# A change to a kernel

A Trainium2 kernel in raw Bass for eight cores. Each change is traced through the code before it is run; then its result is given, and at the end why.

## The inputs

From the reference program:

~~~python
kernel_name = 'mk_hybrid_d1_jaxref_r4_1393a5'
~~~

The reference program's inputs, by name, type and shape, before any split over the cores:

~~~text
L0_attn_a_hidden_states: float32 [16, 1024, 256]
L0_attn_a_Wq: float32 [256, 256]
L0_attn_a_bq: float32 [256]
L0_attn_a_Wk: float32 [256, 256]
L0_attn_a_bk: float32 [256]
L0_attn_a_Wv: float32 [256, 256]
L0_attn_a_bv: float32 [256]
L0_attn_a_Wo: float32 [256, 256]
L0_attn_a_bo: float32 [256]
L0_attn_a_gru_const: float32 [1, 16, 1, 1]
L0_attn_a_gru_W: float32 [8, 16]
L0_attn_a_gru_b: float32 [8]
L0_attn_a_rel_embed: float32 [80, 16]
L0_attn_b_Wqa: float32 [256, 64]
L0_attn_b_Wqb: float32 [64, 256]
L0_attn_b_Wkva: float32 [256, 32]
L0_attn_b_Wkvb: float32 [32, 128]
L0_attn_b_Wout: float32 [256, 256]
L0_attn_b_bout: float32 [256]
L0_ffn_rhs: float32 [256, 256]
~~~

## The kernel

This version passes the check below. Parts that the changes do not touch are left out, as marked.

~~~python
from contextlib import ExitStack
import numpy as np
import concourse.bass as bass
from concourse import mybir
ALU = mybir.AluOpType
ACT = mybir.ActivationFunctionType
F32 = mybir.dt.float32
BF16 = mybir.dt.bfloat16
AX_X = mybir.AxisListType.X
CORES = 8
P = 128
N = 1024
E = 256
H = 16
D = 16
NT = N // P
KE = E // P
# ... lines 18 to 23 stand in the diff
SATURATED = 179
BEFORE = SATURATED - 1
NEAR = 2 * BEFORE + P
REACH = BEFORE + P
RELW = 2 * REACH + 1
STRIP = 16
QSLOT = (0, 0, 0, 1, 1, 2)
KSLOT = (0, 1, 2, 0, 1, 0)
SH_ROW = 6 * D
GT_ROW = SH_ROW + 3
K_NEAR = GT_ROW
K_FAR = GT_ROW + 6
QL, KVL, KVH = 64, 32, 4
# ... lines 37 to 39 left out
MASKED = -1.0e30
LEAD = {False: 0.10, True: 0.20}
def bucket_of(rel):
    half = BUCKETS // 2
    far = np.abs(rel)
# ... lines 45 to 59 left out
        for half in range((end + BANK - 1) // BANK):
# ... lines 61 to 70 left out
def build_kernel(nc, a, out):
    B = a["x"].shape[0]
    def dram(name, shape, dt):
        return nc.dram_tensor(name, shape, dt).ap()
    skew = (dram("skew_bf16", (H, STRIP * RELW), BF16), dram("skew", (H, STRIP * RELW), F32))
    far_rows = dram("far_rows", (6, H, N), BF16)
    rs_row = dram("rs_row", (KE * P,), F32)
    q1 = dram("q1", (B, 3, E, N), BF16)
# ... lines 79 to 89 stand in the diff
    i2 = dram("i2", (B + 1, HG, 3 * G, N), BF16)
    with ExitStack() as life:
        def keep(name, shape, dt):
            return life.enter_context(nc.sbuf_tensor(name, shape, dt))
        ident = keep("ident", [P, P], F32)
        identb = keep("identb", [P, P], BF16)
        qw = keep("qw", [P, KE, E], BF16)
        rs = keep("rs", [P, E], F32)
        eps = keep("eps", [P, 1], F32)
        shared = Shared(keep)
        with ExitStack() as first:
# ... lines 101 to 117 stand in the diff
    def __init__(self, keep):
        self.item = keep("item", [P, KE, N], F32)
        self.rows = keep("rows", [P, 2, N], BF16)
        self.inv_sums = self.rows[0:3 * H, 0]
        self.rows01 = self.rows[64:67]
# ... lines 123 to 134 left out
        self.invert, self.store, self.wait_stored, self.item_in = invert, store, wait_stored, item_in
# ... lines 136 to 148 stand in the diff
        row_bf16 = sb("row_bf16", [H, RELW], BF16)
        row_f32 = sb("row_f32", [H, RELW], F32)
        far = sb("far", [6 * H, 8], F32)
# ... lines 152 to 158 stand in the diff
        wround = sb("wround", [P, 2, KE, E], F32)
        wquant = sb("wquant", [P, KE, E], BF16)
        wqk = sb("wqk", [P, 2, KE, E], F32)
        wvg = sb("wvg", [P, KE, E + 2 * H], F32)
# ... lines 163 to 168 left out
        gb_neg = sb("gb_neg", [P, 2], F32)
# ... lines 170 to 176 stand in the diff
        sd = sb("sd", [P, NT], F32)
# ... lines 178 to 192 stand in the diff
        VG = NT // 2
        gtp = tp[:, 1, 0:BANK].bitcast(BF16)
        gate_tp = tp[0:H, :, BANK:]
        wt_ps = tp[:, 0, 0:KE * E // 2].bitcast(BF16).rearrange("p (k e) -> p k e", k=KE)
# ... lines 197 to 200 left out
        TAB_REL, TAB_FAR = 1, 10
# ... lines 202 to 209 stand in the diff
        s_wt = sem("ffn_weights_turned")
        s_qw = sem("ffn_weights_copied")
        s_rs = sem("ffn_scales_stored")
        s_rs_in = sem("ffn_scales_in")
# ... lines 214 to 217 left out
        pre = sem("constants_set")
# ... lines 219 to 229 left out
        s_gp = sem("gate_steps")
# ... lines 231 to 248 stand in the diff
                def load_x(n):
# ... lines 250 to 252 left out
                def store_strips():
                    sp.wait_ge(s_rows, 2)
# ... lines 255 to 266 stand in the diff
                    sp.dma_start(dst.rearrange("s p n -> p s n"), parts[:, j]).then_inc(s_qk_out[j], 16)
                def store_gates(b):
                    sp.wait_ge(s_gT, b + 1)
# ... lines 270 to 279 stand in the diff
                for dst, src in ((hmask[:], a["hmask"]), (gw8[:], a["gru_w"]), (gb8[:], row(a["gru_b"])),
                                 (gc[:], row(a["gru_const"])), (bv[:], row(a["bv"]))):
                    sp.dma_start(dst, src).then_inc(w_in, 16)
                for n, src in enumerate((a["bq"], a["bk"])):
                    sp.dma_start(bqk[:, n, :], src.rearrange("(k p) -> p k", p=P),
                                 allow_slow_non_contiguous=True).then_inc(w_in, 16)
                for dst, src in ((wvg[:, :, 0:E], a["wv_t"]), (wqk[:, 0], a["wq_t"]), (wqk[:, 1], a["wk_t"])):
# ... lines 287 to 324 stand in the diff
                    wait_past(pool, s_gt, b)
                    pool.tensor_tensor(z[:, 0], gsig[:, :, 1, :], gc[:].unsqueeze(1).to_broadcast([P, NT, H]),
# ... lines 327 to 341 left out
                    pool.tensor_copy(gall[:, b], z[:, 3]).then_inc(s_gp, 1)
# ... lines 343 to 352 left out
            def _(v):
# ... lines 354 to 405 left out
                def normalise(n):
                    v.wait_ge(s_sd, n + 1)
                    v.reciprocal(rstd[:], sd[:]).then_inc(s_rstd, 1)
# ... lines 409 to 415 stand in the diff
                    v.wait_ge(s_tr, KE * n + 2)
                    v.tensor_copy(hT[:, 1, :], tp[:, 1, :]).then_inc(s_hT[1], 1)
# ... lines 418 to 423 left out
                def copy_v(b, half):
# ... lines 425 to 432 stand in the diff
                def low_part(b, j):
                    v.wait_ge(s_high, QK * b + j + 1)
                    v.tensor_tensor(rest[:, j % 2], full[:, j % 2], parts[:, j, 0, :], ALU.subtract).then_inc(s_rest, 1)
                def last_part(b, j):
                    v.wait_ge(s_mid, QK * b + j + 1)
# ... lines 438 to 525 left out
            def _(pe):
# ... lines 527 to 532 left out
                def turn_h(n):
                    pe.wait_ge(s_norm, n + 1)
                    wait_past(pe, s_gT, n)
                    if n == 1:
# ... lines 537 to 543 stand in the diff
                        pe.wait_ge(s_hT[k], b + 1)
# ... lines 545 to 547 left out
                    wait_past(pe, s_ev, QK * b)
# ... lines 549 to 555 left out
                def project_qk(b, j):
                    pe.wait_ge(s_vt, 2 * b + 1)
                    wait_past(pe, s_ev, QK * b + j - 1)
# ... lines 559 to 571 left out
                def turn_gates(b):
                    pe.wait_ge(s_gp, GATE * (b + 1))
                    pe.wait_ge(s_vt, 2 * (b + 1))
# ... lines 575 to 580 left out
                for b in range(B):
# ... lines 582 to 586 left out
                        turn_weights()
# ... lines 588 to 595 stand in the diff
    KT = K0 if causal else K_FAR
    with ExitStack() as ctx:
        def sb(name, shape, dt):
# ... lines 599 to 607 stand in the diff
        mrest = sb("mrest", [P, G * NT], F32)
        mparts = sb("mparts", [P, 3, G * NT], BF16)
        mT = sb("mT", [3 * G * NT, P], BF16)
# ... lines 611 to 617 stand in the diff
        sc = ctx.enter_context(nc.psum_tensor(tag + "sc", [P, 2, N], F32))
        mp = ctx.enter_context(nc.psum_tensor(tag + "mp", [P, 2, BANK], F32))
        op = ctx.enter_context(nc.psum_tensor(tag + "op", [P, N], F32))
# ... lines 621 to 632 stand in the diff
        PV_0 = 2
        s_pv = sem("key_block_summed")
# ... lines 635 to 642 left out
        s_os = life.enter_context(nc.semaphore(tag + "out_copied"))
        O_0 = G * 16
        s_o = life.enter_context(nc.semaphore(tag + "out_stored"))
        DEN_0 = 16
        s_den = life.enter_context(nc.semaphore(tag + "sums_in"))
        s_item = life.enter_context(nc.semaphore(tag + "first_item_in"))
        s_inv = life.enter_context(nc.semaphore(tag + "inverse_steps"))
# ... lines 650 to 658 left out
        loads = 13 + (0 if causal else 2)
# ... lines 660 to 666 left out
        for u, (j, heads, _) in enumerate(todo_s):
# ... lines 668 to 743 left out
        def store_group(sp, b, hg):
            sp.wait_ge(s_os, OS_0 + b * HG + hg + 1)
            sp.dma_start(den[:], OS[D::VW, :].rearrange("g (c n) -> g c n", n=ROW)).then_inc(s_den, 16)
            for g in range(G):
                row = (hg * G + g) * D
                sp.dma_start(o[b, row:row + D, :], OS[g * VW:g * VW + D, :]).then_inc(s_o, 16)
# ... lines 750 to 755 left out
        def wait_stored(sp):
            sp.wait_ge(s_o, O_0 + G * 16 * last)
            sp.wait_ge(s_i, I_0 + 3 * 16 * (last + 1))
        def following(b, hg):
            return (b, hg + 1) if hg + 1 < HG else (b + 1, 0)
# ... lines 761 to 767 stand in the diff
                        krows = k[b, :, hg * G * D:(hg + 1) * G * D, :].rearrange("s (h d) n -> s d h n", h=G)
                    qrows = q[b, :, hg * G * D:(hg + 1) * G * D, :].rearrange("s (h d) n -> s d h n", h=G)
# ... lines 770 to 787 stand in the diff
                        sp.dma_start(QA[hg][SH_ROW + s:SH_ROW + s + 1].rearrange("o g (i c) -> o (g i) c", c=P),
                                     mT[s * G * NT:(s + 1) * G * NT, :]).then_inc(s_sh[hg], 16)
                def load_gates(b, hg, half):
                    cols = slice(half * BANK, (half + 1) * BANK)
                    src = gate[b, hg * G:(hg + 1) * G, cols].rearrange("(o g) n -> o g n", o=1)
                    sp.dma_start(gates[:, :, cols], src.broadcast_to([P, G, BANK])).then_inc(s_gates[half], 16)
                for s, start in ((s_exp, EXP_0), (s_pv, PV_0), (s_max, MAX_0), (s_os, OS_0), (s_o, O_0),
                                 (s_den, DEN_0), (s_i, I_0), (s_prod, PROD_0), (s_near, NEAR_0)):
                    sp.sem_inc(s, start)
# ... lines 797 to 812 stand in the diff
                def turn(b, hg, final):
                    n = b * HG + hg
# ... lines 815 to 829 stand in the diff
                        load_gates(*following(b, hg), 0)
                    if not final:
                        shift(following(b, hg)[1], n + 1)
                    if n == last - 2:
                        sp.wait_ge(s_o, O_0 + G * 16 * HG)
                        sp.wait_ge(s_i, I_0 + 3 * 16 * (HG + 1))
                        sp.dma_start(shared.inv_sums, inverse[1].rearrange("q r n -> (q r) n")).then_inc(s_item, 16)
                        sp.dma_start(shared.item[:], o[0].rearrange("(k p) n -> p k n", p=P)).then_inc(s_item, 16)
                    if not final:
                        store_group(sp, b, hg)
# ... lines 840 to 849 stand in the diff
                        pool.wait_ge(s_exp, EXP_0 + SU * n + through[j])
# ... lines 851 to 853 left out
                def diagonals(b, hg, t):
                    gate = gall[:, b, t, hg * G:(hg + 1) * G].unsqueeze(2).to_broadcast([P, G, P])
                    pool.tensor_tensor(DGB[:, t], ident[:].unsqueeze(1).to_broadcast([P, G, P]), gate,
                                       ALU.mult).then_inc(s_dgb, 1)
                def turn(b, hg, final):
                    n = b * HG + hg
# ... lines 860 to 865 stand in the diff
                            pool.wait_ge(s_gates[0], 16 * (n + 1))
                        if g == 0 and hi > BANK and near_columns(j - 1)[1] <= BANK:
# ... lines 868 to 879 left out
                else:
                    for t in range(NT):
                        diagonals(0, 0, t)
                    for t in range(NT):
                        pool.wait_ge(s_max, MAX_0 + max_through[t])
                        diagonals(*following(0, 0), t)
# ... lines 886 to 899 stand in the diff
                    act.wait_ge(s_den, DEN_0 + 16 * n)
                    if n == 0 and not causal:
                        act.wait_ge(s_select, 2)
                    act.activation(OS[:], op[:], ACT.Copy).then_inc(s_os, 1)
                def turn(b, hg, final):
                    n = b * HG + hg
                    for u, (j, heads, lo) in enumerate(todo_s):
# ... lines 907 to 910 left out
                        act.wait_ge(s_pv, PV_0 + NT * n + j - 1)
# ... lines 912 to 980 left out
            def _(pe):
# ... lines 982 to 988 left out
                def scores(n, hg, u):
# ... lines 990 to 992 left out
                    if causal:
                        for g in heads:
# ... lines 995 to 999 left out
                            for c0, c1 in cut([], base + first, base + N):
                                i = pe.matmul(sc[:, u % 2, c0:c1], KA[hg][0:K0, 0, keys],
                                              QA[hg][0:K0, g, c0 - base:c1 - base], start=opens, stop=True,
                                              skip_group_check=True)
                    else:
# ... lines 1005 to 1007 left out
                        for c0, c1, rows, opens in pieces(todo):
                            i = pe.matmul(sc[:, u % 2, c0:c1], KA[hg][0:rows, g, keys], QA[hg][0:rows, g, c0:c1],
                                          start=opens, stop=True, skip_group_check=True)
# ... lines 1011 to 1016 stand in the diff
                    pe.wait_ge(s_max, MAX_0 + MU * n + max(u - (FIRST_BANKS if n == 0 else 2) + 1, 1 - MAX_0))
# ... lines 1018 to 1021 left out
                    for g in heads:
                        base = (g - heads[0]) * (hi - lo) - lo
                        rows = QA[hg][:, g, i * P:(i + 1) * P]
# ... lines 1025 to 1031 left out
                        far = P * i + P + SATURATED - 1
                        for c0, c1, rowcount in ((lo, min(hi, far), K_NEAR), (max(lo, far), hi, K_FAR)):
                            if c0 < c1:
                                x = pe.matmul(bank[:, base + c0:base + c1], rows[0:rowcount],
                                              KA[hg][0:rowcount, g, c0:c1], start=(c0 == lo), stop=True,
                                              skip_group_check=True)
                        c0, c1 = max(lo, P * i - SATURATED + 1), min(hi, far)
                        if c0 < c1:
                            at = c0 - P * i + BEFORE
                            x = pe.matmul(bank[:, base + c0:base + c1], DGB[:, i, g, :],
                                          tabsb[:, hg * G + g, at:at + c1 - c0], start=False, stop=True,
                                          skip_group_check=True)
                    x.then_inc(s_max_mm, 1)
# ... lines 1045 to 1059 stand in the diff
                def sums(n, b, hg, j, lo, hi):
                    if causal:
                        pe.wait_ge(s_masked, NT * n + j + 1)
                    else:
# ... lines 1064 to 1076 stand in the diff
                    n = b * HG + hg
                    pe.wait_ge(s_sh[hg], 48 * (b + 1))
# ... lines 1079 to 1085 stand in the diff
                            max_scores(m[0], m[2], m[3])
# ... lines 1087 to 1099 left out
def middle_and_tail(nc, tag, a, ident, identb, eps, qw, rs, xin, o, inverse, wo_dram, bo_dram, xout, following, B, shared, rest_of,
                    life=None):
    with ExitStack() as ctx:
        def sb(name, shape, dt):
            return ctx.enter_context(nc.sbuf_tensor(tag + name, shape, dt))
        def sem(name):
            return ctx.enter_context(nc.semaphore(tag + name))
# ... lines 1107 to 1119 left out
        mv = sb("mv", [P, 2, NT, 2], F32)
        sd = sb("sd", [P, 2, NT], F32)
        rstd = sb("rstd", [P, 2, NT], F32)
        first_root = sb("first_root", [P, 1], F32)
        amax = sb("amax", [P, NT], F32)
# ... lines 1125 to 1131 stand in the diff
            rope = sb("rope", [P, 2, N], F32)
            h2 = sb("h2", [P, NT, E], F32)
# ... lines 1134 to 1136 left out
            rest = sb("rest", [P, 3, N], F32)
# ... lines 1138 to 1146 left out
        def v_out(b):
            return ps[:, PAIR[b] + 1, 0:NT * KVH * D].rearrange("p (t c) -> p t c", t=NT)
        yp = ps[:, 2:4, :].rearrange("p k n -> p (k n)").rearrange("p (t c) -> p t c", t=NT)
        w_in = sem("weights_in")
        pre = sem("prepared")
# ... lines 1152 to 1177 left out
        if following:
# ... lines 1179 to 1192 left out
            s_rest = sem("rest")
            s_mid = sem("middle_part")
# ... lines 1195 to 1217 stand in the diff
                def load(n):
                    wait_past(sp, s_y, 2 * n)
                    sp.dma_start(inv_sums, inverse[n + 1].rearrange("q r n -> (q r) n")).then_inc(o_in, 16)
                    sp.dma_start(oT[:], o[n].rearrange("(k p) n -> p k n", p=P)).then_inc(o_in, 16)
                    wait_past(sp, s_x1, 2 * n)
                    sp.dma_start(x[:], xin[n].rearrange("(t p) c -> p t c", p=P)).then_inc(x_in, 16)
# ... lines 1224 to 1229 left out
                def load_group():
                    queries, keys, group_in = early_group
                    for j in range(3):
                        wait_past(sp, s_qk_out[j], 16)
# ... lines 1234 to 1253 left out
                if following:
                    sp.wait_ge(early_group[2], 16 * 14)
                wait_past(sp, s_store, 32 * B)
            @block.gpsimd
            def _(pool):
                pool.memset(unround[:], -ROUND).then_inc(pre, 1)
# ... lines 1260 to 1266 stand in the diff
                    pool.tensor_tensor(x[:], x[:], bo[:].unsqueeze(1).to_broadcast([P, NT, E]), ALU.add).then_inc(s_xb, 1)
                def low_parts(b):
                    for j in range(3):
                        rows = P if j < 2 else KVH * D
# ... lines 1271 to 1403 left out
            def _(act):
# ... lines 1405 to 1413 left out
                def copy_operand(b):
                    for half in range(2):
                        cols = slice(half * BANK, (half + 1) * BANK)
                        wait_past(act, s_tb, 2 * b + half + 1)
                        act.activation(yT[:, :, cols], turned_operand(b)[:, half], ACT.Copy).then_inc(s_yT, 1)
                def copy_turned(b):
                    for k in range(KE):
                        wait_past(act, s_tr, 2 * b + k + 1)
                        act.activation(hT[:, k, :], ps[:, PAIR[b] + k, :], ACT.Copy).then_inc(s_hT, 1)
                def copy_latents(b):
                    act.wait_ge(s_lat_mm, b + 1)
                    act.activation(lat[:], ps[0:QL + KVL, PAIR[b], :], ACT.Copy).then_inc(s_lat, 1)
                def high_part(b, j):
                    rows = P if j < 2 else KVH * D
                    act.wait_ge(s_full, 3 * b + j + 1)
                    wait_past(act, s_qk_out[j], 16 * b)
                    act.activation(parts[0:rows, j, 0], rot[0:rows, j % 2, 2], ACT.Copy).then_inc(s_high, 1)
                def middle_part(b, j):
                    rows = P if j < 2 else KVH * D
                    act.wait_ge(s_rest, 3 * b + j + 1)
# ... lines 1434 to 1441 stand in the diff
                if following:
                    for dst, src in ((wlat[:], a["wlat"].rearrange("(k p) n -> p k n", p=P)), (wqb[:], a["wqb2"]),
                                     (wkv[QL:QL + KVL], a["wkv3"]), (rope[:], a["rope"])):
                        act.dma_start(dst, src).then_inc(w_in, 16)
                act.wait_ge(pre, 2 if following else 1)
                act.activation(first_root[:], eps[:, 0:1], ACT.Sqrt).then_inc(s_table, 1)
# ... lines 1448 to 1586 left out
    slot = np.zeros((6, H, 3), np.float32)
# ... lines 1588 to 1591 left out
    isel = np.zeros((HG, 3, G, HG, G, D), np.float32)
# ... lines 1593 to 1595 left out
    isel = isel.reshape(3 * H, KE, P)
    mask = np.where(np.arange(P)[None, :] > np.arange(P)[:, None], MASKED, 0.0).astype(np.float32)
# ... lines 1598 to 1642 left out
~~~

## The check

Each version is built for the chip and then run in the instruction-level simulator with its race detector on. The run must end, and the outputs must be finite and agree with the reference within bounds. A version can fail by a data race, a semaphore race, a deadlock, NaN or inf, wrong values, a read of memory that it has not written, or a refusal by the build. The simulator fills memory that was never written with NaN and refuses most reads of bytes that still belong to an earlier tile. The race detector takes semaphore waits and drains, with what follows from them, as order. Queue order serves between TensorE's matmuls and transposes, except in the row-tile case below; on another engine it does not order a compute instruction's write after an earlier compute instruction's read, whatever the distance. It also counts as data races, when nothing orders them, two engines on one PSUM bank and 32-partition quadrant, reads included; two matmuls from different row tiles of one tiling mode into one bank and quadrant; and two Pool instructions in which different Q7 cores both read or both write the same 16 partitions, the cores being counted from each operand's start partition. A wait on an engine's compute instruction covers its earlier compute instructions. Most reads of SBUF or PSUM bytes last written under another tensor's name are refused, padding included.

## Change 1, to the kernel above

~~~diff
--- before.py
+++ after.py
@@ -18,6 +18,7 @@
 G = 4
 HG = H // G
 VW = 32
+VS = D + 1
 BANK = 512
 BUCKETS = 80
 EXACT = 20
@@ -79,11 +80,9 @@
     k1 = dram("k1", (B, 3, E, N), BF16)
     g1 = dram("g1", (B, 6, H, N), BF16)
     gate1 = dram("gate1", (B, H, N), F32)
-    v1 = dram("v1", (B, N, H * VW), F32)
     o1 = dram("o1", (B, E, N), F32)
     q2 = dram("q2", (B, 3, E, N), BF16)
     k2 = dram("k2", (B, 3, KVH * D, N), BF16)
-    v2 = dram("v2", (B, N, KVH * VW), F32)
     o2 = dram("o2", (B, E, N), F32)
     x2 = dram("x2", (B, N, E), F32)
     i1 = dram("i1", (B + 1, HG, 3 * G, N), BF16)
@@ -101,17 +100,24 @@
             gall = first.enter_context(nc.sbuf_tensor("gall", [P, B, NT, H], F32))
             tabs = first.enter_context(nc.sbuf_tensor("tabs", [P, H, NEAR], F32))
             tabsb = first.enter_context(nc.sbuf_tensor("tabsb", [P, H, NEAR], BF16))
-            front_a(nc, a, ident, identb, eps, qw, rs, tabs, tabsb, skew, far_rows, rs_row,
-                    gall, q1, k1, g1, gate1, v1, B, shared)
-            first_rest = attend(nc, "A", B, life, ident, identb, q1, k1, v1, o1, i1, shared,
-                                far=(g1, gate1, far_rows, gall, tabs, tabsb), selectors=(a["isel"], a["mask"]))
+            tables_in = [[life.enter_context(nc.semaphore(f"{name}_in{hg}")) for hg in range(HG)]
+                         for name in ("bf16_tables", "tables")]
+            v1 = first.enter_context(nc.sbuf_tensor("values", [P, B, NT, H, VS], F32))
+            first_group = (first.enter_context(nc.sbuf_tensor("first_queries", [K_FAR, G, N], BF16)),
+                           first.enter_context(nc.sbuf_tensor("first_keys", [K_FAR, G, N], BF16)),
+                           life.enter_context(nc.semaphore("first_group_in")))
+            qkv_left = front_a(nc, a, ident, identb, eps, qw, rs, tabs, tabsb, skew, far_rows, rs_row,
+                               gall, q1, k1, g1, gate1, v1, B, shared, tables_in, first_group, life)
+            first_rest = attend(nc, "A", B, life, ident, identb, q1, k1, v1, o1, i1, shared, first_group, qkv_left,
+                                far=(g1, gate1, far_rows, gall, tabs, tabsb, tables_in),
+                                selectors=(a["isel"], a["mask"]))
         early_group = (keep("early_queries", [SH_ROW + 3, G, N], BF16), keep("early_keys", [SH_ROW + 3, 1, N], BF16),
                        life.enter_context(nc.semaphore("early_group_in")))
-        operands = (keep("next_parts", [P, 3, 3, N], BF16), keep("next_v", [P, NT, KVH, VW], F32))
+        operands = (keep("next_parts", [P, 3, 3, N], BF16), keep("next_v", [P, B, NT, KVH, VS], F32))
         parts_left = middle_and_tail(nc, "M", a, ident, identb, eps, qw, rs, a["x"], o1, i1, a["wo"], a["bo"], x2,
-                                     (q2, k2, v2, early_group, operands), B, shared, first_rest, life)
-        second_rest = attend(nc, "C", B, life, ident, identb, q2, k2, v2, o2, i2, shared, early=early_group,
-                             pending=parts_left)
+                                     (q2, k2, early_group, operands), B, shared, first_rest, life)
+        second_rest = attend(nc, "C", B, life, ident, identb, q2, k2, operands[1], o2, i2, shared, early_group,
+                             parts_left)
         middle_and_tail(nc, "T", a, ident, identb, eps, qw, rs, x2, o2, i2, a["wout"], a["bout"], out,
                         None, B, shared, second_rest)
 class Shared:
@@ -136,13 +142,21 @@
 def wait_past(eng, sem, value):
     if value > 0:
         eng.wait_ge(sem, value)
-def front_a(nc, a, ident, identb, eps, qw, rs, tabs, tabsb, skew, far_rows, rs_row, gall, q1, k1, g1, gate1, v1, B, shared):
+def front_a(nc, a, ident, identb, eps, qw, rs, tabs, tabsb, skew, far_rows, rs_row, gall, q1, k1, g1, gate1, vt, B, shared,
+            tables_in, first_group, life):
+    QK = 2 * KE
+    G_OUTS = len(QSLOT) + 1
+    s_qk_out = [life.enter_context(nc.semaphore(f"fa_qk_out{j}")) for j in range(QK)]
+    s_g_out = life.enter_context(nc.semaphore("fa_gate_out"))
+    def wait_stored(sp, b):
+        for j in range(QK):
+            sp.wait_ge(s_qk_out[j], 16 * (b + 1))
+        sp.wait_ge(s_g_out, G_OUTS * 16 * (b + 1))
     with nc.cleanup_on_exit(), ExitStack() as ctx:
         def sb(name, shape, dt):
             return ctx.enter_context(nc.sbuf_tensor(name, shape, dt))
         def sem(name):
             return nc.alloc_semaphore("fa_" + name)
-        QK = 2 * KE
         rel = sb("rel", [BUCKETS, H], F32)
         rel_last = sb("rel_last", [BUCKETS, H], F32)
         onehot = sb("onehot", [BUCKETS, 2, RELW], F32)
@@ -152,7 +166,6 @@
         farb = sb("farb", [6 * H, 3], BF16)
         slot = sb("slot", [6 * H, 3], F32)
         far_wide = sb("far_wide", [6 * H, N], BF16)
-        zero = sb("zero", [6 * H, N], F32)
         w = sb("w", [P, KE, E], F32)
         wmax = sb("wmax", [P, KE], F32)
         wscale = sb("wscale", [P, 2, KE], F32)
@@ -170,7 +183,6 @@
         hmask = sb("hmask", [P, KE, H], F32)
         gc = sb("gc", [P, H], F32)
         x = sb("x", [P, 2, NT, E], F32)
-        h = sb("h", [P, NT, E], F32)
         hT = sb("hT", [P, KE, N], F32)
         st = sb("st", [P, NT, 6], F32)
         mv = sb("mv", [P, NT, 2], F32)
@@ -178,15 +190,15 @@
         rstd = sb("rstd", [P, NT], F32)
         full = shared.item
         rest = sb("rest", [P, 2, N], F32)
+        zero = rest[0:6 * H, 0]
         parts = sb("parts", [P, QK, 3, N], BF16)
-        vt = sb("vt", [P, NT, H, VW], F32)
         gexp = sb("gexp", [P, NT, 2, H], F32)
         gsum = sb("gsum", [P, NT, 2, H], F32)
         gsig = sb("gsig", [P, NT, 2, H], F32)
         z = sb("z", [P, 5, NT, H], F32)
         gs = sb("gs", [P, NT, 3, H], BF16)
         gT = sb("gT", [3 * H, N], BF16)
-        gate_rows = sb("gate_rows", [H, 2, BANK], F32)
+        gate_rows = shared.out[0:H].rearrange("h (k n) -> h k n", k=2)
         tp = ctx.enter_context(nc.psum_tensor("tp", [P, KE, N], F32))
         qp = ctx.enter_context(nc.psum_tensor("qp", [P, 2, N], F32))
         vg = [m[:, :, :].rearrange("p k n -> p (k n)").rearrange("p (t c) -> p t c", c=BANK) for m in (tp, qp)]
@@ -202,8 +214,9 @@
         s_tab = sem("table_rows_ready")
         s_rows = sem("table_rows_copied")
         s_strip = sem("table_strips_stored")
-        s_tabs = sem("tables_in")
+        bf16_tables_in, f32_tables_in = tables_in
         s_far_out = sem("far_rows_stored")
+        s_ones = sem("row_constants_set")
         w2_in = sem("ffn_weights_in")
         s_w = sem("ffn_weight_steps")
         W_SCALE, W_QUANT = 2, 7
@@ -231,18 +244,14 @@
         GATE = 9
         s_gt = sem("gate_turned")
         s_gT = sem("gate_copied")
-        s_g_out = sem("gate_out")
-        G_OUTS = len(QSLOT) + 1
         s_v = sem("v_gate_mm")
         s_vt = sem("v_copied")
-        s_v_out = sem("v_out")
         s_qk = sem("qk_mm")
         s_ev = sem("qk_copied")
         s_high = sem("high_part")
         s_rest = sem("rest")
         s_mid = sem("middle_part")
         s_cut = sem("low_part")
-        s_qk_out = [sem(f"qk_out{j}") for j in range(QK)]
         with nc.Block() as block:
             @block.sync
             def _(sp):
@@ -255,12 +264,29 @@
                     for way, row in ((0, row_bf16), (1, row_f32)):
                         sp.dma_start(skew[way].rearrange("h (r w) -> h r w", w=RELW),
                                      row[:].unsqueeze(1).to_broadcast([H, STRIP, RELW])).then_inc(s_strip, 16)
-                def load_tables():
-                    sp.wait_ge(s_strip, 32)
-                    for way, dst in ((0, tabsb), (1, tabs)):
-                        skewed = skew[way][:, 0:STRIP * (RELW - 1)].rearrange("h (r w) -> r h w", w=RELW - 1)
+                def load_tables(hg):
+                    heads = slice(hg * G, (hg + 1) * G)
+                    for way, dst, landed in ((0, tabsb, bf16_tables_in[hg]), (1, tabs, f32_tables_in[hg])):
+                        skewed = skew[way][heads, 0:STRIP * (RELW - 1)].rearrange("h (r w) -> r h w", w=RELW - 1)
                         for first in range(0, P, STRIP):
-                            sp.dma_start(dst[first:first + STRIP], skewed[:, :, P - first:P - first + NEAR]).then_inc(s_tabs, 16)
+                            sp.dma_start(dst[first:first + STRIP, heads],
+                                         skewed[:, :, P - first:P - first + NEAR]).then_inc(landed, 16)
+                def load_first_group():
+                    queries, keys, landed = first_group
+                    wait_stored(sp, 0)
+                    sp.wait_ge(s_far_out, 16)
+                    sp.wait_ge(s_ones, 2)
+                    qrows = q1[0, :, 0:G * D, :].rearrange("s (h d) n -> s d h n", h=G)
+                    krows = k1[0, :, 0:G * D, :].rearrange("s (h d) n -> s d h n", h=G)
+                    for slot in range(6):
+                        rows = slice(slot * D, (slot + 1) * D)
+                        sp.dma_start(queries[rows], qrows[QSLOT[slot]]).then_inc(landed, 16)
+                        sp.dma_start(keys[rows], krows[KSLOT[slot]]).then_inc(landed, 16)
+                    for rows, dst in ((0, queries), (1, keys)):
+                        sp.dma_start(dst[SH_ROW:SH_ROW + 3],
+                                     shared.rows01[:, rows:rows + 1].to_broadcast([3, G, N])).then_inc(landed, 16)
+                    sp.dma_start(queries[GT_ROW:GT_ROW + 6], g1[0, :, 0:G, :]).then_inc(landed, 16)
+                    sp.dma_start(keys[GT_ROW:GT_ROW + 6], far_rows[:, 0:G, :]).then_inc(landed, 16)
                 def store_qk(b, j):
                     sp.wait_ge(s_cut, QK * b + j + 1)
                     dst = (q1, k1)[j // KE][b, :, (j % KE) * P:(j % KE + 1) * P, :]
@@ -270,10 +296,6 @@
                     for n, part in enumerate(QSLOT):
                         sp.dma_start(g1[b, n], gT[part * H:(part + 1) * H, :]).then_inc(s_g_out, 16)
                     sp.dma_start(gate1[b], gate_rows[:].rearrange("h k n -> h (k n)")).then_inc(s_g_out, 16)
-                def store_v(b):
-                    sp.wait_ge(s_vt, 2 * (b + 1))
-                    sp.dma_start(v1[b].rearrange("(t p) c -> p t c", p=P),
-                                 vt[:].rearrange("p t h c -> p t (h c)")).then_inc(s_v_out, 16)
                 load_x(0)
                 sp.dma_start(ident[:], a["ident"]).then_inc(w_in, 16)
                 row = lambda t: t.rearrange("(o n) -> o n", o=1).broadcast_to([P, t.shape[0]])
@@ -287,38 +309,39 @@
                     sp.dma_start(dst, src.rearrange("(k p) n -> p k n", p=P)).then_inc(w_in, 16)
                 load_x(1)
                 store_strips()
-                load_tables()
+                sp.wait_ge(s_w, W_SCALE)
+                sp.dma_start(rs_row.rearrange("(t p) -> p t", p=P), wscale[:, 0, :],
+                             allow_slow_non_contiguous=True).then_inc(s_rs, 16)
                 sp.wait_ge(s_tv, TAB_FAR)
                 sp.dma_start(far_rows.rearrange("s h n -> (s h) n"), far_wide[:]).then_inc(s_far_out, 16)
+                sp.wait_ge(s_rs, 16)
+                sp.dma_start(rs[:], rs_row.rearrange("(o n) -> o n", o=1).broadcast_to([P, E])).then_inc(s_rs_in, 16)
+                sp.wait_ge(s_strip, 32)
+                load_tables(0)
                 for b in range(B):
-                    store_v(b)
-                    if b == 0:
-                        sp.wait_ge(s_w, W_SCALE)
-                        sp.dma_start(rs_row.rearrange("(t p) -> p t", p=P), wscale[:, 0, :],
-                                     allow_slow_non_contiguous=True).then_inc(s_rs, 16)
                     store_qk(b, 0)
-                    if b == 0:
-                        sp.wait_ge(s_rs, 16)
-                        sp.dma_start(rs[:], rs_row.rearrange("(o n) -> o n", o=1).broadcast_to([P, E])).then_inc(s_rs_in, 16)
                     store_qk(b, 1)
                     store_gates(b)
                     for j in range(2, QK):
                         store_qk(b, j)
                     if b + 2 < B:
                         load_x(b + 2)
+                    if b == 0:
+                        load_first_group()
+                        load_tables(1)
+                for hg in range(2, HG):
+                    load_tables(hg)
                 sp.wait_ge(s_rs_in, 16)
-                sp.wait_ge(s_far_out, 16)
-                sp.wait_ge(s_tabs, 16 * 2 * P // STRIP)
-                sp.wait_ge(s_v_out, 16 * B)
-                sp.wait_ge(s_g_out, G_OUTS * 16 * B)
-                for j in range(QK):
-                    sp.wait_ge(s_qk_out[j], 16 * B)
             @block.gpsimd
             def _(pool):
                 pool.memset(eps[:], EPS).then_inc(pre, 1)
                 pool.memset(vt[:], 0.0).then_inc(pre, 1)
                 pool.wait_ge(pre, 2)
-                pool.memset(vt[:, :, :, D:D + 1], 1.0).then_inc(pre, 1)
+                pool.memset(vt[:, :, :, :, D:D + 1], 1.0).then_inc(pre, 1)
+                pool.wait_ge(pre, 3)
+                pool.memset(shared.rows01[:, 0], 0.0).then_inc(s_ones, 1)
+                pool.memset(shared.rows01[:, 1], 1.0).then_inc(s_ones, 1)
+                pool.wait_ge(s_ones, 2)
                 def gate_steps(b):
                     turn = GATE * b
                     pool.wait_ge(s_gr, b + 1)
@@ -409,7 +432,7 @@
                     v.wait_ge(s_rstd, n + 1)
                     wait_past(v, s_tr, KE * n)
                     for t in range(NT):
-                        i = v.tensor_scalar(h[:, t, :], x[:, n % 2, t, :], mv[:, t, 0:1], rstd[:, t:t + 1],
+                        i = v.tensor_scalar(x[:, n % 2, t, :], x[:, n % 2, t, :], mv[:, t, 0:1], rstd[:, t:t + 1],
                                             ALU.subtract, ALU.mult)
                     i.then_inc(s_norm, 1)
                 def copy_turned(n):
@@ -425,8 +448,7 @@
                     v.wait_ge(s_ge, 2 * b + 2 - half)
                     if b == 0:
                         v.wait_ge(pre, 3)
-                    wait_past(v, s_v_out, 16 * b)
-                    v.tensor_tensor(vt[:, half * VG:(half + 1) * VG, :, 0:D],
+                    v.tensor_tensor(vt[:, b, half * VG:(half + 1) * VG, :, 0:D],
                                     vg[half][:, :, 0:E].rearrange("p t (h d) -> p t h d", h=H),
                                     bv[:].rearrange("p (h d) -> p h d", h=H).unsqueeze(1).to_broadcast([P, VG, H, D]),
                                     ALU.add).then_inc(s_vt, 1)
@@ -537,7 +559,7 @@
                         pe.wait_ge(s_qw, 1)
                     for k in range(KE):
                         for t in range(NT):
-                            i = pe.transpose(tp[:, k, t * P:(t + 1) * P], h[:, t, k * P:(k + 1) * P], ident[:])
+                            i = pe.transpose(tp[:, k, t * P:(t + 1) * P], x[:, n % 2, t, k * P:(k + 1) * P], ident[:])
                         i.then_inc(s_tr, 1)
                 def project_v_gates(b):
                     for k in range(KE):
@@ -588,8 +610,8 @@
                     project_qk(b, 2)
                     turn_gates(b)
                     project_qk(b, 3)
-def attend(nc, tag, B, life, ident, identb, q, k, v, o, inverse, shared, far=None, selectors=None, early=None,
-           pending=None):
+    return wait_stored
+def attend(nc, tag, B, life, ident, identb, q, k, values, o, inverse, shared, early, pending, far=None, selectors=None):
     causal = far is None
     KG = 1 if causal else G
     K0 = SH_ROW + 3
@@ -599,9 +621,8 @@
             return ctx.enter_context(nc.sbuf_tensor(tag + name, shape, dt))
         def sem(name):
             return ctx.enter_context(nc.semaphore(tag + name))
-        QA = [early[0] if causal and n == 0 else sb(f"QA{n}", [KT, G, N], BF16) for n in range(4)]
-        KA = [early[1] if causal and n == 0 else sb(f"KA{n}", [KT, KG, N], BF16) for n in range(4)]
-        VA = [sb(f"VA{n}", [P, NT, KG * VW], F32) for n in range(2)]
+        QA = [early[0] if n == 0 else sb(f"QA{n}", [KT, G, N], BF16) for n in range(4)]
+        KA = [early[1] if n == 0 else sb(f"KA{n}", [KT, KG, N], BF16) for n in range(4)]
         prob = sb("prob", [P, 2, G, N], F32)
         OS, rows01, maskb = shared.out, shared.rows01, shared.maskb
         mx = sb("mx", [P, 2, G, NT], F32)
@@ -611,7 +632,8 @@
         ROW = G * N // P
         den, iden, iparts = shared.den, shared.iden, shared.iparts
         if not causal:
-            g1, gate, far_rows, gall, tabs, tabsb = far
+            g1, gate, far_rows, gall, tabs, tabsb, (bf16_tables_in, f32_tables_in) = far
+            table_landed = 16 * P // STRIP
             gates = sb("gates", [P, G, N], F32)
             near = sb("near", [P, 2, NEAR], F32)
             DGB = shared.item[:].rearrange("p k n -> p (k n)").bitcast(BF16).rearrange("p (t g c) -> p t g c", t=NT, g=G)
@@ -621,12 +643,10 @@
         mtp = mp[:, 1, :].bitcast(BF16)
         s_set = sem("prepared")
         s_ones = sem("ones")
-        s_ones_in = sem("first_ones_in")
         s_select_in = sem("selectors_in")
         s_select = sem("selectors_bf16")
         s_masked = sem("later_keys_cleared")
         s_ld = [sem(f"group_in{n}") for n in range(4)]
-        s_v_ld = [sem(f"v_in{n}") for n in range(2)]
         s_scores = sem("scores_ready")
         EXP_0 = 2
         s_exp = sem("exp_done")
@@ -761,7 +781,7 @@
         with nc.Block() as block:
             @block.sync
             def _(sp):
-                def load(b, hg, n):
+                def load(b, hg):
                     if causal:
                         krows = k[b, :, hg * D:(hg + 1) * D, :].rearrange("s (h d) n -> s d h n", h=1)
                     else:
@@ -770,18 +790,12 @@
                     for slot in range(6):
                         rows = slice(slot * D, (slot + 1) * D)
                         sp.dma_start(QA[hg][rows], qrows[QSLOT[slot]]).then_inc(s_ld[hg], 16)
-                        if n > 0:
-                            sp.dma_start(KA[hg][rows], krows[KSLOT[slot]]).then_inc(s_ld[hg], 16)
-                    if n > 0:
-                        sp.dma_start(QA[hg][SH_ROW:SH_ROW + 3],
-                                     rows01[:, 0:1].to_broadcast([3, G, N])).then_inc(s_ld[hg], 16)
+                        sp.dma_start(KA[hg][rows], krows[KSLOT[slot]]).then_inc(s_ld[hg], 16)
+                    sp.dma_start(QA[hg][SH_ROW:SH_ROW + 3],
+                                 rows01[:, 0:1].to_broadcast([3, G, N])).then_inc(s_ld[hg], 16)
                     if not causal:
                         sp.dma_start(QA[hg][GT_ROW:GT_ROW + 6], g1[b, :, hg * G:(hg + 1) * G, :]).then_inc(s_ld[hg], 16)
-                    if not causal and n > 0:
                         sp.dma_start(KA[hg][GT_ROW:GT_ROW + 6], far_rows[:, hg * G:(hg + 1) * G, :]).then_inc(s_ld[hg], 16)
-                def load_v(b, hg):
-                    cols = slice(hg * KG * VW, (hg + 1) * KG * VW)
-                    sp.dma_start(VA[hg % 2][:], v[b, :, cols].rearrange("(t p) c -> p t c", p=P)).then_inc(s_v_ld[hg % 2], 16)
                 def shift(hg, n):
                     sp.wait_ge(s_mT, n + 1)
                     for s in range(3):
@@ -797,16 +811,13 @@
                 if causal:
                     pending.store(sp)
                 else:
-                    load(0, 0, 0)
-                    sp.wait_ge(s_set, 2)
+                    pending(sp, 0)
                 for n in range(1, 4):
                     sp.dma_start(KA[n][SH_ROW:SH_ROW + 3],
                                  rows01[:, 1:2].to_broadcast([3, KG, N])).then_inc(s_set, 16)
+                load(0, 1)
                 if not causal:
                     load_gates(0, 0, 0)
-                load(0, 1, 1)
-                load_v(0, 0)
-                if not causal:
                     sp.dma_start(OS[0:3 * H, 0:KE * P], selectors[0].rearrange("r k p -> r (k p)")).then_inc(s_select_in, 16)
                     sp.dma_start(OS[:, KE * P:(KE + 1) * P], selectors[1]).then_inc(s_select_in, 16)
                 shift(0, 0)
@@ -815,15 +826,16 @@
                     if not causal:
                         sp.wait_ge(s_prod, PROD_0 + SU * n)
                         load_gates(b, hg, 1)
-                    if not final:
-                        nb, nh = following(b, hg)
-                        sp.wait_ge(s_pv, PV_0 + NT * n)
-                        load_v(nb, nh)
                     if not (isinstance(b, int) and b == B - 1 and hg >= HG - 2):
                         b2, h2 = following(*following(b, hg))
-                        if causal and (b2, h2) == (B - 1, 0):
-                            pending.wait_stored(sp)
-                        load(b2, h2, n + 2)
+                        if (b2, h2) == (B - 1, 0):
+                            if causal:
+                                pending.wait_stored(sp)
+                            else:
+                                pending(sp, B - 1)
+                        if n > 1:
+                            sp.wait_ge(s_pv, PV_0 + NT * (n - 1))
+                        load(b2, h2)
                     store_inverse(sp, n)
                     if not causal and not final:
                         sp.wait_ge(s_prod, PROD_0 + SU * n + through[max(j for j in range(NT) if near_columns(j)[0] < BANK)])
@@ -840,10 +852,6 @@
                 visit(sp, turn)
             @block.gpsimd
             def _(pool):
-                if not causal:
-                    pool.memset(rows01[:, 0], 0.0).then_inc(s_set, 1)
-                    pool.memset(rows01[:, 1], 1.0).then_inc(s_set, 1)
-                    pool.wait_ge(s_set, 2)
                 def clear_later_keys(b, hg, final):
                     n = b * HG + hg
                     for j in range(NT):
@@ -860,6 +868,8 @@
                     after_next = None
                     if not (isinstance(b, int) and b == B - 1 and hg >= HG - 2):
                         after_next = following(*following(b, hg))
+                    if b == 0:
+                        pool.wait_ge(f32_tables_in[hg], table_landed)
                     for u, (j, (g,), _) in enumerate(todo_s):
                         lo, hi, place = near_columns(j)
                         if u == 0:
@@ -886,14 +896,6 @@
                     visit(pool, turn)
             @block.scalar
             def _(act):
-                if not causal:
-                    first_keys = (k[0, :, 0:KG * D, :]).rearrange("s (h d) n -> s d h n", h=KG)
-                    for slot in range(6):
-                        act.dma_start(KA[0][slot * D:(slot + 1) * D], first_keys[KSLOT[slot]]).then_inc(s_ld[0], 16)
-                    act.dma_start(KA[0][GT_ROW:GT_ROW + 6], far_rows[:, 0:G, :]).then_inc(s_ld[0], 16)
-                    act.wait_ge(s_set, 2)
-                    act.dma_start(QA[0][SH_ROW:SH_ROW + 3], rows01[:, 0:1].to_broadcast([3, G, N])).then_inc(s_ld[0], 16)
-                    act.dma_start(KA[0][SH_ROW:SH_ROW + 3], rows01[:, 1:2].to_broadcast([3, KG, N])).then_inc(s_ones_in, 16)
                 def copy_out(n):
                     act.wait_ge(s_pv, PV_0 + NT * (n + 1))
                     act.wait_ge(s_o, O_0 + G * 16 * n)
@@ -1011,6 +1013,8 @@
                     i.then_inc(s_scores, 1)
                 def max_scores(n, hg, u):
                     i, heads, lo, hi = todo_m[u]
+                    if not causal and u == 0 and n < HG:
+                        pe.wait_ge(bf16_tables_in[hg], table_landed)
                     if not causal and (u == 0 or todo_m[u - 1][0] != i):
                         pe.wait_ge(s_dgb, NT * n + i + 1)
                     bank = max_bank(n, u)
@@ -1045,15 +1049,11 @@
                 def turn_maxima(n):
                     pe.wait_ge(s_m, 5 * (n + 1))
                     pe.transpose(mtp[0:3 * G * NT, 0:P], mparts[:].rearrange("p s m -> p (s m)"), identb[:]).then_inc(s_mt, 1)
-                if causal:
-                    pe.wait_ge(early[2], 16 * (loads + 1))
-                else:
-                    pe.wait_ge(s_ones_in, 16)
-                    pe.wait_ge(s_ld[0], 16 * loads)
+                pe.wait_ge(early[2], 16 * (loads + 1))
                 for u in range(MU):
                     max_scores(0, 0, u)
                 turn_maxima(0)
-                pe.wait_ge(s_set, (0 if causal else 2) + 16 * 3)
+                pe.wait_ge(s_set, 16 * 3)
                 pe.wait_ge(s_ld[1], 16 * loads)
                 for u in range(EARLY):
                     max_scores(1, 1, u)
@@ -1064,13 +1064,12 @@
                         pe.wait_ge(s_exp, EXP_0 + SU * n + through[j])
                     if j == 0 and lo == 0:
                         pe.wait_ge(s_os, OS_0 + n)
-                        pe.wait_ge(s_v_ld[hg % 2], 16 * (2 * b + hg // 2 + 1))
                     for g in range(G):
-                        kg = 0 if causal else g
+                        head = hg if causal else hg * G + g
                         for c0, c1 in cut([], lo, hi):
-                            x = pe.matmul(op[32 * g:32 * g + VW, c0:c1], VA[hg % 2][:, j, kg * VW:(kg + 1) * VW],
+                            x = pe.matmul(op[VW * g:VW * g + VS, c0:c1], values[:, b, j, head, :],
                                           prob[:, j % 2, g, c0:c1], start=(j == 0 and c0 % BANK == 0),
-                                          stop=(j == NT - 1), tile_position=(0, 32 * g), skip_group_check=True)
+                                          stop=(j == NT - 1), tile_position=(0, VW * g), skip_group_check=True)
                     if hi == N:
                         x.then_inc(s_pv, 1)
                 def turn(b, hg, final):
@@ -1079,7 +1078,7 @@
                     for i, (u, j, lo, hi) in enumerate(steps):
                         maxima = planned(i, b, hg)
                         if maxima and maxima[0][3] == 0:
-                            early_one = 1 if causal and maxima[0][2] == 0 else 0
+                            early_one = 1 if maxima[0][2] == 0 else 0
                             pe.wait_ge(s_ld[maxima[0][2]], 16 * loads * (maxima[0][1] + 1 - early_one))
                         if len(maxima) > 1:
                             m = maxima.pop(0)
@@ -1125,7 +1124,7 @@
         scale = sb("scale", [P, NT], F32)
         inv = sb("inv", [P, NT], F32)
         if following:
-            q2, k2, v2, early_group, (parts, vt) = following
+            q2, k2, early_group, (parts, vt) = following
             wlat = sb("wlat", [P, KE, QL + KVL], F32)
             wqb = sb("wqb", [QL, 2, E], F32)
             wkv = sb("wkv", [QL + KVL, 3, KVH * D], F32)
@@ -1195,23 +1194,18 @@
             s_cut = life.enter_context(nc.semaphore(tag + "low_part"))
             s_qk_out = [life.enter_context(nc.semaphore(f"{tag}qk_out{n}")) for n in range(3)]
             s_v = sem("v_mm")
-            s_vt = life.enter_context(nc.semaphore(tag + "v_copied"))
-            s_v_out = life.enter_context(nc.semaphore(tag + "v_out"))
+            s_vt = sem("v_copied")
         def store_qkv(sp, b):
             for j in range(3):
                 sp.wait_ge(s_cut, 3 * b + j + 1)
                 rows = P if j < 2 else KVH * D
                 dst = q2[b, :, j * P:(j + 1) * P, :] if j < 2 else k2[b]
                 sp.dma_start(dst.rearrange("s p n -> p s n"), parts[0:rows, j]).then_inc(s_qk_out[j], 16)
-            wait_past(sp, s_vt, b + 1)
-            sp.dma_start(v2[b].rearrange("(t p) c -> p t c", p=P),
-                         vt[:].rearrange("p t h c -> p t (h c)")).then_inc(s_v_out, 16)
         def store_last_qkv(sp):
             store_qkv(sp, B - 1)
         def wait_qkv_stored(sp):
             for j in range(3):
                 sp.wait_ge(s_qk_out[j], 16 * B)
-            sp.wait_ge(s_v_out, 16 * B)
         with nc.Block() as block:
             @block.sync
             def _(sp):
@@ -1260,7 +1254,7 @@
                 if following:
                     pool.memset(vt[:], 0.0).then_inc(s_blank, 1)
                     pool.wait_ge(s_blank, 1)
-                    pool.memset(vt[:, :, :, D:D + 1], 1.0).then_inc(pre, 1)
+                    pool.memset(vt[:, :, :, :, D:D + 1], 1.0).then_inc(pre, 1)
                 pool.wait_ge(bo_in, 16)
                 def add_bias(n):
                     pool.wait_ge(x_in, 16 * (n + 1))
@@ -1434,8 +1428,7 @@
                     act.activation(parts[0:rows, j, 1], rest[0:rows, j], ACT.Copy).then_inc(s_mid, 1)
                 def copy_v(b):
                     act.wait_ge(s_v, b + 1)
-                    wait_past(act, s_v_out, 16 * b)
-                    act.activation(vt[:, :, :, 0:D], v_out(b).rearrange("p t (h d) -> p t h d", h=KVH), ACT.Copy).then_inc(s_vt, 1)
+                    act.activation(vt[:, b, :, :, 0:D], v_out(b).rearrange("p t (h d) -> p t h d", h=KVH), ACT.Copy).then_inc(s_vt, 1)
                 act.dma_start(wo[:], wo_dram.rearrange("(k p) n -> p k n", p=P)).then_inc(wo_in, 16)
                 act.dma_start(x[:], xin[0].rearrange("(t p) c -> p t c", p=P)).then_inc(x_in, 16)
                 act.dma_start(bo[:], bo_dram.rearrange("(o n) -> o n", o=1).broadcast_to([P, E])).then_inc(bo_in, 16)
~~~

### Trace

1. The diff, in order.
- `VS = D + 1` is 17. DRAM `v1` and `v2` go.
- `values`, `first_queries` and `first_keys` are new SBUF tensors, with table and first-group semaphores in `life`. `next_v` gains B.
- `front_a`: `s_qk_out` and `s_g_out` move to `life`, and `wait_stored(sp, b)` is returned. `zero` aliases `rest`, `h` goes, and `gate_rows` aliases `shared.out[0:H]`.
- `front_a` SP: `load_tables(hg)`, `load_first_group`, no `store_v`. The closing waits on far rows, tables, v, gates and q/k go.
- `front_a` Pool: the `rows01` memsets move here. `normalise` writes `x` in place. `copy_v` writes `vt[:, b]`.
- `attend`: group 0 is preloaded, `VA` and `load_v` go, and `load` has a new gate. Selectors still go to `OS`. PE and Pool gain table waits. The PV matmul writes 17 rows at `VW * g`.
- `middle_and_tail`: the v2 store goes, and `vt` is indexed by b.

2. First-group count. Six slots give 12 DMAs, the constant rows 2, and the gate and far rows 2: 16 increments of 16. PE waits `16 * (loads + 1)`. `load` now gives 12 + 1 + 2 = 15 = `loads` (13 + 2), so 256 is exact. The causal side has 13 and 14, matching `16 * 14`. `early_one` now covers both attentions for group 0, whose b = 1 load is the first on `s_ld[0]`: 1 + 1 − 1 = 1. The counts close.

3. Constants. Pool runs the `rows01` memsets, `s_ones` reaches 2, and SP waits 2 before the broadcasts. The `KA[n]` constant loads in `attend` give 3 × 16 on `s_set`, and PE waits 48. Key rows for group 0 come from `load_first_group`. This closes.

4. Tables. P / STRIP = 8 DMAs per way and group, so 128. `table_landed = 16 * P // STRIP` = 128. PE waits on `bf16_tables_in[hg]` at u = 0 for n < 4, and Pool on `f32_tables_in[hg]` for b = 0. Both tables are in `first`, which outlives `attend` A. These DMAs deliberately stay in flight over the end of the front block, so they are protected by semaphores instead of by the block's end.

5. In-place `x`. `normalise` reads and writes equal addresses, and its `wait_past(v, s_tr, KE * n)` covers the previous transposes. `load_x(b + 2)` comes after SP has waited for `s_cut` of item b, which is downstream of that item's transposes. The hazard closes on that chain.

6. Values. Pool clears all of `vt` and then sets column 16 after `pre` = 2. `copy_v` at b = 0 waits `pre` 3. For later b the same engine has already seen that wait. Each b has its own slice, so dropping the `s_v_out` wait is harmless.

7. What remains in flight after the front block? The last trip issues `store_qk(B-1, 0)`, `store_qk(B-1, 1)`, `store_gates(B-1)`, `store_qk(B-1, 2)` and `store_qk(B-1, 3)`. For B = 2 (the code's batch split by `b`, `B - 1` and `following` has more than one item), the following SP lines are `load_tables(2)`, `load_tables(3)` and `sp.wait_ge(s_rs_in, 16)`. None waits `s_g_out` = 7 × 16 × 2 = 224 or `s_qk_out[j]` = 32. The only printed front wait on them is `wait_stored(sp, 0)`: 112 and 16.

8. Does `attend` order its first writes after them? Its SP starts with `pending(sp, 0)`, again only 112 and 16. It then issues the `KA` constants, `load(0, 1)`, `load_gates(0, 0, 0)` and `sp.dma_start(OS[0:3 * H, 0:KE * P], selectors[0]...)`. `OS` is `shared.out`. The last `store_gates` reads `gate_rows`, now `shared.out[0:H]`, in `gate1[b]` <- `gate_rows`. The selector DMA writes rows 0–47, columns 0–255, including 16 rows that the gate store reads. Both are issued from SP, but the Trainium skill's DMA page, "Two DMAs through the same engine are not ordered", says a dependent DMA needs the first one's completion semaphore. `pending(sp, B - 1)` comes only at turn n = 2. The read and write are unordered.

9. A second case. `parts` is opened by front's `sb` in `ctx`, so its space returns at the end of front. It holds 4 × 3 × 1024 × 2 = 24576 bytes per partition, and the q/k stores of item B − 1 read it. `attend` then opens three `QA` and three `KA` (48 KiB) and `prob` (32 KiB) over released space. The printed front tensors before `parts` come to roughly 60 KiB, so `prob` probably covers it; exact addresses need left-out lines. Turns 0 and 1 write `prob` before `pending(sp, B - 1)`. The removed final waits were what protected this reuse. `gT` has the same exposure through the `g1` stores.

10. PV output. `op[VW * g:VW * g + VS]` writes rows 0–16, 32–48, 64–80 and 96–112. `act.activation(OS[:], op[:], ACT.Copy)` still reads all 128 rows. The old 32-column operand filled every row with zeros or sums; now this matmul does not write rows 17–31 of each quadrant. The PSUM page says a matmul leaves the data of unaddressed partitions untouched. `tp` and `qp` fill all eight banks in front, so those rows hold data under another name unless another matmul writes them first. The later uses, `OS[D::VW]` and `OS[g * VW:g * VW + D]`, skip those rows, but the copy itself reads them. That is a separate refusal at the first `copy_out`.

11. Weighing. The operand counts, constants, tables and v slices hold. Two faults stand: the front's last stores left unguarded, and the full read of `op`. The selector write into `OS` is issued before the first attention turn, well before `copy_out(0)`, and no printed wait orders it after the gate store on any schedule. The forecast is a data race first, with the unwritten PSUM rows as the next failure.

Verdict before the run: it fails with a data race (chance of passing: 6 in 100).

### Result

The version failed with a data race.

~~~text
RaceCondition: Single-core race (core 0)
WRITE(Amx) without proper synchronization with prior op READ(parts) that updates fa_qk_out3 to 32, but this WRITE only waited on fa_qk_out3 >= 16. The prior op is SDMA packets on HWDGE queue of SP (qSPDynamicHW) engines 0,1,2,3,4,5,6,7,8,9,10,11,12,13,14,15 (#87 on engine 0).
Prior Instruction I-161 :  SP DMACopy wait:S[fa_low_part]>=8 out=[dt.bfloat16@k1_set+917504:[[1024, 128], [262144, 3], [1, 1024]]] in=[dt.bfloat16@parts_set+9216:[[12288, 128], [1024, 3], [1, 1024]]] queue=qSPDynamicHW mode=Copy oob_is_err=True cce_op=AluOpType.bypass single_packet=False ant_dge_precooked=True  update:S[fa_qk_out3]+=16
Current Instruction I-2457 : DVE TensorReduce wait:S[Amax_scores_ready]>=1 out=[dt.float32@Amx_set:[[64, 128], [8, 1]]] in=[dt.float32@Amp_set:[[1024, 128], [512, 1], [1, 512]]] op=AluOpType.max axis=AxisListType.X  update:S[Amax_done]++1
~~~

## Why change 1 failed

Another version passed the same check. Against the failing version:

~~~diff
--- before.py
+++ after.py
@@ -332,6 +332,7 @@
                 for hg in range(2, HG):
                     load_tables(hg)
                 sp.wait_ge(s_rs_in, 16)
+                wait_stored(sp, B - 1)
             @block.gpsimd
             def _(pool):
                 pool.memset(eps[:], EPS).then_inc(pre, 1)
~~~

`store_qk(B-1, 3)` copies `parts[:, j]` to `k1` by DMA. The message gives it as I-161, waiting `fa_low_part >= 8`, so QK × B = 4 × 2 and B = 2. It adds the second 16 to `fa_qk_out3`, making 32.

`parts` belongs to front's `ctx`, so its space is free when `front_a` ends. Change 1 removed `sp.wait_ge(s_qk_out[j], 16 * B)` and the gate wait there. What stands before attention is `wait_stored(sp, 0)` in `load_first_group` and `pending(sp, 0)`, both for 16 on each q/k store semaphore and 112 on `s_g_out`. The wait for 32, `pending(sp, B - 1)`, comes only in turn 2. Before that, I-2457, the DVE reduce into `mx` (`Amx`), writes bytes that the copy may still be reading.

The rule comes from the message: the write "only waited on fa_qk_out3 >= 16".

The repair adds `wait_stored(sp, B - 1)` as the last SP line of the front block. It waits 32 on each of four q/k semaphores and 7 × 16 × 2 = 224 on `s_g_out`, so it is a cure. A chip could be harmed: by the DMA page only the full count of a DMA's completion semaphore, not a partial one, means that all its data has landed, and a late read would store maxima into `k1`. Not run on a chip.

The trace in hindsight. The forecast was right. Steps 7 and 9 decided it: the last item's stores have waits for 16 only, and `parts` is released under them. Step 9 guessed `prob` from a partial space sum with left-out lines; the message names `Amx`, while a `prob` overlap stays untested.

Step 8's selector write over `gate_rows` is not the reported pair; it is likely real, not run, and the passing version's wait for 224 orders it.

Step 11 is false in "Two faults stand" and "the unwritten PSUM rows as the next failure", as is step 10's "That is a separate refusal at the first `copy_out`". The passing version keeps the 17-row matmul and full `op` copy and passes; what satisfies that read is not printed. Step 7's B = 2 is confirmed by `fa_low_part >= 8`.

To carry over. When a change moves a block's closing DMA waits to a later phase, check for the last item that each source buffer released at the block's end has its full semaphore count waited for before any new tensor in that space is written.
